# A change to a kernel

A Trainium2 kernel in raw Bass. Each change is traced through the code before it is run; then its result is given, and at the end why.

## The inputs

The reference program's inputs, by name, type and shape:

~~~text
x: float32 [50000, 160]
src: int32 [25000]
dst: int32 [25000]
edge_attr_10: float32 [25000, 10]
edge_attr_16: float32 [25000, 16]
edge_attr_4: float32 [25000, 4]
edge_attr_8: float32 [25000, 8]
node_vec1: float32 [50000, 1]
node_vec1_n2: float32 [50000, 1]
node_vec1_n3: float32 [50000, 1]
L0_gnn_W_sc_s: float32 [64, 64]
L0_gnn_W_sc_v: float32 [32, 32]
L0_gnn_W1_s: float32 [64, 64]
L0_gnn_W1_v: float32 [32, 32]
L0_gnn_W2_s: float32 [96, 64]
L0_gnn_W2_v: float32 [96, 32]
L0_gnn_W3: float32 [96, 1]
L0_gnn_fcW1: float32 [8, 64]
L0_gnn_fcW2: float32 [64, 192]
L1_gnn_W_si0: float32 [64, 64]
L1_gnn_W_si1: float32 [32, 32]
L1_gnn_W_l1_0: float32 [64, 64]
L1_gnn_W_l1_1: float32 [32, 32]
L1_gnn_W_l2_00: float32 [64, 64]
L1_gnn_W_l2_10: float32 [32, 64]
L1_gnn_W_l2_01: float32 [64, 32]
L1_gnn_W_l2_11: float32 [32, 32]
L1_gnn_W_fc1: float32 [10, 100]
L1_gnn_W_fc2: float32 [100, 192]
L2_gnn_Wfc1: float32 [16, 64]
L2_gnn_Wfc2: float32 [64, 192]
L2_gnn_Wsc0: float32 [64, 64]
L2_gnn_Wsc1: float32 [32, 32]
L2_gnn_Wl1_0: float32 [64, 64]
L2_gnn_Wl1_1: float32 [32, 32]
L2_gnn_Wl2_s: float32 [96, 64]
L2_gnn_Wl2_v: float32 [96, 32]
L2_gnn_Wa: float32 [96, 1]
L3_gnn_Ws_sc_a: float32 [64, 64]
L3_gnn_Wv_sc_a: float32 [32, 32]
L3_gnn_Ws_sc_c: float32 [64, 64]
L3_gnn_Wv_sc_c: float32 [32, 32]
L3_gnn_Ws_l1_a: float32 [64, 64]
L3_gnn_Wv_l1_a: float32 [32, 32]
L3_gnn_Ws_l1_c: float32 [64, 64]
L3_gnn_Wv_l1_c: float32 [32, 32]
L3_gnn_W_fc1: float32 [10, 100]
L3_gnn_W_fc2: float32 [100, 192]
L3_gnn_Ws_l2_a: float32 [96, 96]
L3_gnn_Wv_l2_a: float32 [96, 96]
L3_gnn_Ws_l2_c: float32 [96, 96]
L3_gnn_Wv_l2_c: float32 [96, 96]
L3_gnn_Ws_l3: float32 [96, 64]
L3_gnn_Wv_l3: float32 [96, 32]
~~~

## The kernel

This version passes the check below. Parts that the changes do not touch are left out, as marked.

~~~python
import numpy as np
import concourse.bass as bass
from concourse import mybir
from contextlib import ExitStack
N_NODES, N_EDGES = 50000, 25000
S, V = 64, 32
F = S + 3 * V
XW = F + 4
CH = 128
P = 128
BT = 4
NBLK = 100
NP = NBLK * BT * P
NPAIR = 98
NT = 2 * NPAIR
EP = NT * P
EA = 38
RING = 8
TRING = 4
SQRT_LAG = [2, 2, 2, 3]
APPLY_LAG = [4, 3, 3, 4]
STORE_LAG = [5, 4, 4, 5]
A_LEAD = [5, 2, 2, 2]
QUAD = 4
NRING = 8
XGR = 4
AW = 2 + F
AW3 = 2 * F
MW = 24
XC = 4 + 2 * F + 4 + 2 * 30
EA_AT = 2 * F + 8
W1C = 2 * F
SCC = BT * F + S
MR = 2 + S + V
FAR = 262144.0
R3 = float(1.0 / np.sqrt(3.0))
C_S, C_X = float(np.sin(np.pi / 8.0)), float(np.cos(np.pi / 8.0))
EPS = 1e-5
SORT_COLS = 784
ZN = 3240
TWO_PI_HI = 6.28125
TWO_PI_LO = float(2 * np.pi - 6.28125)
GUESS = float(0x5f3759df)
ROUND = 12582912.0
r = lambda n: float(1.0 / np.sqrt(float(n)))
LAYERS = [
# ... lines 47 to 55 left out
NAMES = [
# ... lines 57 to 67 left out
PACKED = [L["hid"] == 64 for L in LAYERS]
FC1C = [P if PACKED[l] else 2 * P for l in range(4)]
FC2C = [384 if PACKED[l] else 192 for l in range(4)]
WAT, WCOLS = [], 0
for l, L in enumerate(LAYERS):
    at = {}
    for key, width in (('fc1', FC1C[l]), ('fc2', FC2C[l]), ('w1', W1C * L["groups"])):
        at[key] = WCOLS
# ... lines 76 to 78 left out
SC_ALL = sum(SCC * m["groups"] for m in LAYERS)
L2_AT, W2_AT, SMALL = 0, 480, 480 + 3 * AW
def laid_out(w):
    main = np.zeros((P, WCOLS), np.float32)
    small = np.zeros((P, SMALL), np.float32)
    self_rows = np.zeros((P, SC_ALL), np.float32)
    for l, L in enumerate(LAYERS):
        n, at, G = NAMES[l], WAT[l], L["groups"]
# ... lines 87 to 120 left out
    return main, small, self_rows
def back(k, turn, lag, ring=RING):
    return (k - lag) % ring, turn + (k - lag) // ring
def steps(eng, first, last, steady, body, ring=RING):
    lo, hi = steady
    for q in range(first, lo):
        body(q, q % ring, q // ring)
    with eng.Fori(0, (hi - lo) // ring) as i:
        for k in range(ring):
            body(i * ring + (lo + k), k, i + lo // ring)
    for q in range(hi, last):
        body(q, q % ring, q // ring)
def within(q, lo, hi):
    return lo <= q < hi if isinstance(q, int) else True
def wait(eng, sem, value):
    if isinstance(value, int) and value <= 0:
        return
    eng.wait_ge(sem, value)
def alone(eng, passed):
    eng.sem_inc(passed, 1)
def build(nc, nodes, front, back_rows, gate_rows, pairs, eattr, main, small, self_rows, mark_rows, out):
    f32, i32 = mybir.dt.float32, mybir.dt.int32
    ALU, ACT, AX = mybir.AluOpType, mybir.ActivationFunctionType, mybir.AxisListType
    ctx = ExitStack()
    with ctx:
        def sb(name, shape, dt=f32):
            return ctx.enter_context(nc.sbuf_tensor(name, shape, dt))
        def sem(name):
            return ctx.enter_context(nc.semaphore(name))
        def sems(name, n):
            return [sem(f"{name}{i}") for i in range(n)]
        xtab = [nodes] + [nc.dram_tensor(f"x_after_{l}", (NP, F), f32, kind="Internal").ap() for l in range(3)]
        agg = nc.dram_tensor("aggregates", (NP, AW), f32, kind="Internal").ap()
        rec_pairs = nc.dram_tensor("sorted_pairs", (EP, 2), i32, kind="Internal").ap()
        rec_attr = nc.dram_tensor("sorted_attr", (EP, EA), f32, kind="Internal").ap()
        dst_row = nc.dram_tensor("sorted_dst", (1, EP), f32, kind="Internal").ap()
        dst_row0 = nc.dram_tensor("given_dst", (1, EP), f32, kind="Internal").ap()
        same_all = sb("same_all", [P, EP])
        meta_all = sb("meta_all", [P, NPAIR, MW])
# ... lines 160 to 165 left out
        ident = sb("ident", [P, P])
# ... lines 167 to 169 left out
        zeros = sb("zeros", [P, 324])
# ... lines 171 to 185 left out
        arena = sb("arena", [P, NRING * BT * (F + AW)])
# ... lines 187 to 207 left out
        of_extra = sb("of_extra", [P, 2])
        def part(a, n, rows=NPAIR):
            return arena[0:rows, a:a + n]
        pairs0 = part(0, 512).bitcast(i32)
# ... lines 212 to 231 left out
        sort_s = arena[:, 6932:6948]
        sort_pair = arena[:, 6948:6950].bitcast(i32)
        sort_attr = arena[:, 6952:6952 + EA]
        attr_rows = same_all[0:NPAIR, 4096:4096 + 256 * EA]
        raw = nT[:, :, :].rearrange("p b c -> p (b c)")[:, 0:SMALL]
        l2_rows = arena[:, 6990:6990 + 4 * MR]
        two_banks = [ctx.enter_context(nc.psum_tensor(f"bank{i}", [P, 1024], f32)) for i in range(4)]
        bank = [two_banks[i // 2][:, (i % 2) * 512:(i % 2) * 512 + 512] for i in range(8)]
        passed = {e: sem(f"passed_{e}") for e in ("sp", "gp", "pe", "dve", "act")}
        filled = sem("filled")
        given_in = sem("given_in")
        viol_ready, viol_summed, flag_ready = sem("viol_ready"), sem("viol_summed"), sem("flag_ready")
        dcol_turned = sem("dcol_turned")
        copied, sort_dma, pos_ready, sort_io, sort_chain = (sem("copied"), sem("sort_dma"), sem("pos_ready"),
                                                            sem("sort_io"), sem("sort_chain"))
        ranks_free = sem("ranks_free")
        bcast_in, scattered, iota_ready = sem("bcast_in"), sem("scattered"), sem("iota_ready")
        records_ready = sem("records_ready")
        rows_blank = sem("rows_blank")
        rows_in, attr_in0, weights_in, gates_in = sem("rows_in"), sem("attr_in0"), sem("weights_in"), sem("gates_in")
        ident_ready, ident_a = sem("ident_ready"), sem("ident_a")
        chain = sem("chain")
        fields_ready, fields_turned = sem("fields_ready"), sem("fields_turned")
        l2_turned, l2_copied, l2_product = sem("l2_turned"), sem("l2_copied"), sem("l2_product")
        dst_out, dst_in, weights_ready, same_ready = sem("dst_out"), sem("dst_in"), sem("weights_ready"), sem("same_ready")
        dst_in_first = sem("dst_in_first")
        meta_ready = sem("meta_ready")
        CHAIN_DST = 7
        blank_ready = sem("blank_ready")
        zeroed = sem("zeroed")
        marks_kept = sem("marks_kept")
        marks_in, index_ready, count_kept, count_chain, dst_ready = sems("marks_in", XGR), sem("index_ready"), sem("count_kept"), sem("count_chain"), sem("dst_ready")
        extra_gated, tot_summed = sem("extra_gated"), sem("tot_summed")
# ... lines 265 to 275 left out
        TRIG_OPS, ROOT_OPS = 7, 12
# ... lines 277 to 288 left out
        EDGE_STEADY = (RING, 96)
        FIRST_STEADY = (2 * RING, 96)
        NODE_STEADY = (NRING, 96)
        LOADS_STEADY = (NRING, 88)
        def edge_count(l, q):
            return q + (l * NPAIR + 1)
        def slot_count(l, k, turn):
            return turn + (l * slot_uses[k] + 1)
        def given_count(l, k, turn):
            return turn * (RING // XGR) + (k // XGR + l * len(range(k % XGR, NPAIR, XGR)) + 1)
        def node_count(l, b):
            return b + (l * NBLK + 1)
        node_uses = [len(range(k, NBLK, NRING)) for k in range(NRING)]
        def node_slot(l, k, turn):
            return turn + (l * node_uses[k] + 1)
        def bank_of(G, k, j):
            if G == 2:
                return bank[4 + j], 0
            return (bank[4 + 2 * (k % 2)], j * F) if j < 3 else (bank[5 + 2 * (k % 2)], 0)
        block = ctx.enter_context(nc.Block())
        flat = lambda ap: ap.rearrange("e c -> (e c)")
        pair_rows = lambda ap: ap.rearrange("(q e) c -> q (e c)", q=NPAIR)
        def edge_rows_before(ap):
            return flat(ap)[510:510 + 512 * (NPAIR - 1)].rearrange("(q c) -> q c", c=512)
        @block.sync
        def _(sp):
            sp.dma_start(pairs0, pair_rows(pairs)).then_inc(given_in, 16)
            sp.wait_ge(filled, 1)
            sp.dma_start(prev0[1:NPAIR, :], edge_rows_before(pairs)).then_inc(given_in, 16)
            sp.dma_start(prev0[0:1, 2:512], pair_rows(pairs)[0:1, 0:510]).then_inc(given_in, 16)
            sp.wait_ge(records_ready, 1)
            sp.wait_ge(rows_blank, 1)
            sp.dma_start(pairs1, pair_rows(rec_pairs)).then_inc(rows_in, 16)
            sp.dma_start(prev1[1:NPAIR, :], edge_rows_before(rec_pairs)).then_inc(rows_in, 16)
            sp.dma_start(prev1[0:1, 2:512], pair_rows(rec_pairs)[0:1, 0:510]).then_inc(rows_in, 16)
            sp.dma_start(next1[0:NPAIR - 1, :], pair_rows(rec_pairs)[1:NPAIR, 0:2]).then_inc(rows_in, 16)
            sp.dma_start(attr_rows, pair_rows(rec_attr)).then_inc(attr_in0, 16)
            sp.wait_ge(chain, CHAIN_DST)
            sp.dma_start(dst_row.rearrange("o (q e) -> (o q) e", q=NPAIR), dst1).then_inc(dst_out, 16)
            sp.wait_ge(dst_out, 16)
            sp.wait_ge(meta_ready, 1)
            piece = EP // 7
            def bring_dst(c, landed):
                sp.dma_start(same_all[:, c * piece:(c + 1) * piece], dst_row[:, c * piece:(c + 1) * piece].to_broadcast([P, piece]))\
                    .then_inc(landed, 16)
            bring_dst(6, dst_in_first)
            for l in range(4):
                L = LAYERS[l]
                def edge_loads(q, k, turn):
                    if within(q, 0, NPAIR):
# ... lines 339 to 350 left out
                                     ea[:, bass.ds(pair, 1), :, L["at"]:L["at"] + L["rad"]]
                                     .rearrange("p o t c -> p (o t) c")).then_inc(ea_in[k % XGR], 16)
                        if l == 0 and isinstance(q, int) and RING - 1 <= q < RING + 5:
                            if q == RING - 1:
                                sp.wait_ge(zeroed, 64)
                            bring_dst(5 - (q - (RING - 1)), dst_in)
                if l == 0:
                    sp.wait_ge(meta_ready, 1)
                else:
                    sp.wait_ge(sc_ready, 2 * NBLK * l)
                sp.dma_start(sc[l], self_rows[:, WAT[l]['sc']:WAT[l]['sc'] + SCC * L["groups"]]).then_inc(sc_in, 16)
                if l == 2:
                    sp.wait_ge(dst_ready, 1)
                steps(sp, 0, NPAIR, EDGE_STEADY if l else FIRST_STEADY, edge_loads)
                if l == 0:
                    sp.dma_start(gate_all[:, :], gate_rows).then_inc(gates_in, 16)
                xrows = xtab[l].rearrange("(b p t) c -> b p (t c)", p=P, t=BT)
                arows = agg.rearrange("(b p t) c -> b p (t c)", p=P, t=BT)
# ... lines 369 to 372 left out
                def aggregate_load(b, k):
                    at = b if isinstance(b, int) else sp.snap(b)
                    if l in (0, 3):
                        wait(sp, x_added, b + ({0: 1, 3: NBLK + 1}[l] - NRING) if not isinstance(b, int) or b >= NRING else 0)
                    elif not isinstance(b, int) or b >= NRING:
                        wait(sp, sc_ready, 2 * (b + (l * NBLK + 1 - NRING)))
                    alone(sp, passed["sp"])
                    sp.dma_start(an[:, k].rearrange("p t c -> p (t c)"),
                                 arows[bass.ds(at, 1)].rearrange("o p c -> (o p) c")).then_inc(a_in[k], 16)
                def node_loads(b, k, turn):
                    if isinstance(b, int) and b == 0:
                        for n in range(A_LEAD[l]):
                            aggregate_load(n, n)
                    at = b if isinstance(b, int) else sp.snap(b)
                    wait(sp, stored[k], node_slot(l, k, turn - 1) * 16)
                    alone(sp, passed["sp"])
                    sp.dma_start(xn[:, k], xrows[bass.ds(at, 1)].rearrange("o p c -> (o p) c")).then_inc(x_in[k], 16)
                    if within(b, 0, NBLK - A_LEAD[l]):
                        aggregate_load(b + A_LEAD[l], (k + A_LEAD[l]) % NRING)
                steps(sp, 0, NBLK, NODE_STEADY if l else LOADS_STEADY, node_loads, NRING)
            for k in range(NRING):
                sp.wait_ge(stored[k], 16 * 4 * node_uses[k])
        @block.gpsimd
        def _(gp):
            gp.memset(ident[:, :], 0.0).then_inc(ident_a, 1)
            gp.wait_ge(ident_a, 1)
            gp.affine_select(out=ident[:, :], in_=ident[:, :], compare_op=ALU.not_equal, fill=1.0, base=0,
                             pattern=[[-1, P]], channel_multiplier=1).then_inc(ident_ready, 1)
            gp.dma_start(rec_pairs.rearrange("(q e) c -> q (e c)", q=P), pairs.rearrange("(q e) c -> q (e c)", q=P)).then_inc(copied, 16)
            gp.dma_start(rec_attr.rearrange("(q e) c -> q (e c)", q=P), eattr.rearrange("(q e) c -> q (e c)", q=P)).then_inc(copied, 16)
            gp.wait_ge(copied, 32)
            gp.wait_ge(flag_ready, 1)
            unsorted = gp.value_load(flag, min_val=0, max_val=1)
            with gp.If(unsorted > 0):
                gp.iota(sort_a.bitcast(i32), pattern=[[1, SORT_COLS]], base=0, channel_multiplier=0).then_inc(iota_ready, 1)
                gp.iota(sort_s[:, 0:1].bitcast(i32), pattern=[[0, 1]], base=0, channel_multiplier=1).then_inc(iota_ready, 1)
                gp.dma_start(dst_row0.rearrange("o (q e) -> (o q) e", q=NPAIR), dst0).then_inc(sort_dma, 16)
                gp.wait_ge(sort_dma, 16)
                gp.wait_ge(zeroed, 64)
                gp.dma_start(same_all[:, :].rearrange("p (a n) -> p a n", n=EP // 4),
                             dst_row0.rearrange("o (a n) -> o a n", n=EP // 4).to_broadcast([P, 4, EP // 4])).then_inc(bcast_in, 16)
                gp.sem_inc(ranks_free, 1)
                with gp.Fori(0, NT) as t:
                    gp.dma_start(sort_pair, pairs[bass.ds(t * P, P), :]).then_inc(sort_io, 16)
                    gp.dma_start(sort_attr, eattr[bass.ds(t * P, P), :]).then_inc(sort_io, 16)
                    gp.wait_ge(sort_io, t * 32 + 32)
                    gp.wait_ge(pos_ready, t + 1)
                    alone(gp, passed["gp"])
                    at = bass.IndirectOffsetOnAxis(ap=sort_s[:, 8:9].bitcast(i32), axis=0)
                    gp.indirect_dma_start(rec_pairs, at, sort_pair, None).then_inc(scattered, 16)
                    gp.indirect_dma_start(rec_attr, at, sort_attr, None).then_inc(scattered, 16)
                    gp.wait_ge(scattered, t * 32 + 32)
                    gp.sem_inc(ranks_free, 1)
            gp.engine_nop().then_inc(records_ready, 1)
            gp.wait_ge(meta_ready, 1)
            for l in range(4):
                def edge_moves(q, k, turn):
                    if within(q, 0, NPAIR):
# ... lines 431 to 435 left out
                        for t in range(2):
                            at = bass.IndirectOffsetOnAxis(ap=meta[:, k, t:t + 1].bitcast(i32), axis=0)
                            if l == 0:
                                gp.indirect_dma_start(xg[:, k % XGR, t * XW:(t + 1) * XW], None, (front, back_rows)[t], at).then_inc(gathered[k], 16)
                            else:
                                gp.indirect_dma_start(xg[:, k % XGR, 4 + t * F:4 + (t + 1) * F], None, xtab[l], at).then_inc(gathered[k], 16)
                    if within(q, 6, NPAIR + 6):
                        kk, tt = back(k, turn, 6)
                        if l == 0 and isinstance(q, int) and q == 6:
                            gp.wait_ge(zeroed, 64)
                        if l < 3:
                            gp.wait_ge(tot_out, edge_count(l, q - 6))
                        else:
# ... lines 449 to 459 left out
                def bring_gates(b, k):
                    at = b * (BT * 3)
                    if not isinstance(b, int):
                        at = gp.snap(at)
                    wait(gp, y_sum, node_count(l, b + 1 - NRING))
                    alone(gp, passed["gp"])
                    gp.tensor_copy(attr[:, k:k + 2].rearrange("p r t c -> p (r t c)"), gate_all[:, bass.ds(at, 2 * BT * 3)])\
                        .then_inc(attr_copied, 2)
                def angle_step(n, b, k, turn):
# ... lines 469 to 484 left out
                    elif n == 2:
                        after(1)
                        gp.tensor_scalar(turns, angle, float(0.5 / np.pi), ROUND, ALU.mult, ALU.add).then_inc(pool_chain, QUAD)
                    elif n == 3:
                        after(2)
# ... lines 490 to 502 left out
                def make_gates(b, k):
                    four = slice(k, k + QUAD)
                    wait(gp, y_sum, b + (QUAD - NRING))
                    gp.wait_ge(sin_ready, b + QUAD)
                    alone(gp, passed["gp"])
                    for n in range(2):
                        last = gp.tensor_tensor(gates[:, four, :, n], waves[:, four, n], attr[:, four, :, 0], ALU.mult)
                    last.then_inc(gates_ready, QUAD)
# ... lines 511 to 526 left out
                def gate_and_add(b, k, turn):
# ... lines 528 to 530 left out
                    def angle_steps(*which):
                        if within(b, 0, NBLK - QUAD):
                            for n in which:
                                angle_step(n, *coming)
# ... lines 535 to 544 left out
                    x = xn[:, k].rearrange("p (t c) -> p t c", t=BT)
                    gp.tensor_tensor(row, row, gates[:, k, :, 0:1].to_broadcast([P, BT, F]), ALU.mult).then_inc(gated, 1)
                    angle_steps(*((), (1,), (4,), ())[part])
                    gp.wait_ge(gated, b + 1)
# ... lines 549 to 575 left out
                def node_moves(b, k, turn):
                    if l and k % 2 == 0 and within(b, 0, NBLK):
                        bring_gates(b, k)
                    if l == 0:
                        gate_and_add(b, k, turn)
                    if l == 1:
                        bring_marks(b, k, turn)
                    if l == 3:
                        add_both(b, k, turn)
                steps(gp, 0, NBLK + (0, NPAIR + XGR - NBLK, 0, APPLY_LAG[3])[l], NODE_STEADY, node_moves, NRING)
        @block.tensor
        def _(pe):
            pe.wait_ge(ident_ready, 1)
            pe.wait_ge(viol_ready, 1)
            nc.tensor.matmul(bank[0][0:1, 0:1], viol, ones[0:NPAIR, 0:1], start=True, stop=True).then_inc(viol_summed, 1)
            for t in range(2):
                last = nc.tensor.transpose(bank[1][:, t * NPAIR:(t + 1) * NPAIR], dst0[:, t * P:(t + 1) * P],
                                           ident[0:NPAIR, 0:NPAIR])
            last.then_inc(dcol_turned, 1)
            pe.wait_ge(fields_ready, 1)
            pe.wait_ge(attr_in0, 16)
            rows = attr_rows.rearrange("q (t e c) -> q t e c", t=2, c=EA)
            cols = [f[:, t * P:(t + 1) * P] for f in (src1, idx1, dst1, carry1) for t in range(2)]
            cols += [rows[:, t, :, c] for t in range(2) for c in range(4)]
            for n, c in enumerate(cols):
                o = (n % 4) * NPAIR
                last = nc.tensor.transpose(bank[2 + n // 4][:, o:o + NPAIR], c, ident[0:NPAIR, 0:NPAIR])
            last.then_inc(fields_turned, 1)
            o = L2_AT
            pe.wait_ge(weights_in, 32)
            for j in range(4):
                last = nc.tensor.transpose(bank[6][0:96, 96 * j:96 * j + 96], raw[0:96, o + 96 * j:o + 96 * j + 96],
                                           ident[0:96, 0:96])
            last.then_inc(l2_turned, 1)
            pe.wait_ge(l2_copied, 1)
            for j in range(4):
                a, b = (384, 448) if j < 2 else (448, 480)
                at = (0, 64, 128, 160)[j]
                last = nc.tensor.matmul(bank[7][0:MR, at:at + b - a], l2_rows[0:96, MR * j:MR * (j + 1)],
                                        raw[0:96, o + a:o + b], start=True, stop=True)
            last.then_inc(l2_product, 1)
            pe.wait_ge(weights_ready, 1)
            pe.wait_ge(meta_ready, 1)
            for l in range(4):
                L = LAYERS[l]
                G = L["groups"]
# ... lines 622 to 709 left out
                def node_products(b, k, turn):
# ... lines 711 to 726 left out
                    if G == 1:
                        A, B = bank[4 + 2 * (kk % 2)], bank[5 if l == 0 else 5 + 2 * (kk % 2)]
                        fresh = l == 0
                        def last_tile():
                            if not fresh:
                                mm(B[:, 0:F], ident[:, :], an[:, kk, 3, 2:AW], start=True, stop=False)
                            mm(B[:, 0:F], turned_x[4], sc[l][:, 3 * F + S:4 * F + S], start=fresh, stop=False)
                            mm(B[:, 0:S], turned_x[3], sc[l][:, 3 * F:3 * F + S], start=False, stop=True).then_inc(sc_ready, 1)
# ... lines 735 to 750 left out
                    else:
                        two = lambda ap, n: ap.rearrange("p (g c) -> p g c", c=n)
                        W = two(sc[l], SCC)
                        def product(j, lo, hi, c, at, **flags):
                            return mm(two(bank[4 + j][:, 0:2 * F], F)[:, :, lo:hi], turned_x[c], W[:, :, at:at + hi - lo], **flags)
# ... lines 756 to 773 left out
        def _(act):
            act.dma_start(weights[:, :], main).then_inc(weights_in, 16)
            act.dma_start(raw, small).then_inc(weights_in, 16)
            act.wait_ge(blank_ready, 1)
            zrows = flat(agg).rearrange("(p c m n) -> c p m n", p=P, m=5, n=ZN)
            for c in range(4):
                act.dma_start(zrows[c], same_all[:, None, 0:ZN].to_broadcast([P, 5, ZN])).then_inc(zeroed, 16)
            act.wait_ge(meta_ready, 1)
            act.wait_ge(weights_ready, 1)
            for l in range(4):
                L = LAYERS[l]
                G = L["groups"]
                tb = [bank[4], bank[7]] if G == 1 else [bank[7], bank[7]]
                def edge_copies(q, k, turn):
                    k2 = k % 2
                    has_new, has_old = within(q, 0, NPAIR), within(q, 2, NPAIR + 2)
                    if has_new:
                        act.wait_ge(turned, edge_count(l, q))
                        wait(act, f_ready, edge_count(l, q - 2))
                        nc.scalar.activation(xT[:, k2, :], bank[0][:, 0:3 * P], ACT.Copy).then_inc(turned_out, 1)
                    if has_old:
                        act.wait_ge(summed[1], edge_count(l, q - 2))
                        wait(act, tot_ready[1], edge_count(l, q - 3))
                        nc.scalar.activation(aggT[:, 1, :], bank[6][0:MR, :], ACT.Copy).then_inc(summed_out[1], 1)
                    if has_new:
                        act.wait_ge(h_ready, edge_count(l, q))
                        wait(act, w_ready, edge_count(l, q - 2))
                        width = FC1C[l]
                        nc.scalar.activation(hT[:, k2, 0:width], bank[1][:, 0:width],
                                             ACT.Silu if L["silu"] else ACT.Relu, scale=L["hs"]).then_inc(h_act, 1)
                    def totals(t):
                        kk, tt = back(k, turn, 2)
                        act.wait_ge(tot_ready[t], edge_count(l, q - 2))
                        nc.scalar.activation(w2[l][0:1, 1 - t, :], tb[t][0:1, 0:aw[l]], ACT.Copy).then_inc(carried[1 - t], 1)
                        if t == 1 and (l or within(q, 6, NPAIR + 6)):
                            k6, t6 = back(k, turn, 6)
                            wait(act, spread[k6], slot_count(l, k6, t6) * 32)
                        if l == 1 and (not isinstance(q, int) or q >= 6):
                            act.wait_ge(count_kept, q - 5)
                        if l < 2:
                            last = nc.scalar.activation(tot[:, kk % TRING, t, 0:AW], tb[t][:, 0:AW], ACT.Copy)
                        elif l == 2:
                            nc.scalar.activation(of_extra[:, t:t + 1], tb[t][:, 0:1], ACT.Copy,
                                                 scale=meta[:, kk, 18 + 3 * t:19 + 3 * t]).then_inc(extra_gated, 1)
                            act.wait_ge(extra_gated, 2 * q - (2 + t))
                            alone(act, passed["act"])
                            last = nc.scalar.activation(tot[:, kk % TRING, t, 2:AW], tb[t][:, 2:AW], ACT.Copy,
                                                        scale=of_extra[:, t:t + 1])
                        else:
                            for g in range(2):
                                last = nc.scalar.activation(tot[:, kk % TRING, t, 2 + g * F:2 + (g + 1) * F], tb[t][:, g * F:(g + 1) * F],
                                                            ACT.Copy, scale=meta[:, kk, 19 + 3 * t + g:20 + 3 * t + g])
                        last.then_inc(tot_out if t == 0 else carried_tot, 1)
                    if has_old:
                        totals(1)
                    if has_new and G == 2:
                        act.wait_ge(f_ready, edge_count(l, q))
                        wait(act, msg_ready, edge_count(l, q - 2))
                        for t in range(2):
                            last = nc.scalar.activation(fsum[:, k2, t, :], bank[3 + t][:, 0:F], ACT.Copy,
                                                        scale=meta[:, k, 14 + 2 * t:15 + 2 * t])
                        last.then_inc(fa_out, 1)
                    if has_old:
                        totals(0)
                steps(act, 0, NPAIR + 2, EDGE_STEADY, edge_copies)
                def sines(b, k):
                    four = slice(k, k + QUAD)
                    act.wait_ge(trig_ready, b + QUAD)
                    wait(act, gates_ready, b + (QUAD - NRING))
                    nc.scalar.activation(trig[:, four, 0], trig[:, four, 5], ACT.Abs).then_inc(abs_ready, QUAD)
                    nc.scalar.activation(waves[:, four, 0, :], trig[:, four, 5], ACT.Sin)
                    act.wait_ge(abs_ready, b + QUAD)
                    nc.scalar.activation(waves[:, four, 1, :], trig[:, four, 0], ACT.Sin, scale=-1.0,
                                         bias=half_pi[:, :]).then_inc(sin_ready, QUAD)
# ... lines 848 to 893 left out
        def _(dve):
            count = [0]
            def link(ins):
                count[0] += 1
                ins.then_inc(chain, 1)
                dve.wait_ge(chain, count[0])
            nc.vector.memset(same_all[:, 0:ZN], 0.0).then_inc(blank_ready, 1)
            nc.vector.memset(prev0, -1)
            nc.vector.memset(ones[:, :], 1.0)
            nc.vector.memset(half_pi[:, :], float(np.pi / 2))
            nc.vector.memset(eps[:, :], EPS)
            link(nc.vector.memset(zeros[:, :], 0.0))
# ... lines 906 to 909 left out
            link(nc.vector.memset(meta_all[:, :, 14:MW], 0.0))
            dve.wait_ge(given_in, 48)
            nc.vector.tensor_copy(dst0, pairs0.rearrange("q (e c) -> q e c", c=2)[:, :, 1])
            link(nc.vector.tensor_copy(prv0, prev0.rearrange("q (e c) -> q e c", c=2)[:, :, 1]))
            link(nc.vector.tensor_tensor(less0, dst0, prv0, ALU.is_lt))
            nc.vector.tensor_reduce(viol, less0, AX.X, ALU.max).then_inc(viol_ready, 1)
            dve.wait_ge(viol_summed, 1)
            nc.vector.tensor_scalar(flag, bank[0][0:1, 0:1], 0.5, None, ALU.is_gt).then_inc(flag_ready, 1)
            dve.wait_ge(dcol_turned, 1)
            link(nc.vector.tensor_copy(dcol0.rearrange("p q t -> p t q"),
                                       bank[1][:, 0:2 * NPAIR].rearrange("p (t q) -> p t q", t=2)))
            dve.wait_ge(flag_ready, 1)
            unsorted = dve.value_load(flag, min_val=0, max_val=1)
            with dve.If(unsorted > 0):
# ... lines 924 to 930 left out
                CH = EP // SORT_COLS
# ... lines 932 to 934 left out
                    def then(ins, at):
                        ins.then_inc(sort_chain, 1)
                        dve.wait_ge(sort_chain, at)
                        alone(dve, passed["dve"])
# ... lines 939 to 971 left out
            nc.vector.tensor_tensor(carry1[:, 127:128], dst1[:, 127:128], dst1[:, 128:129], ALU.is_equal)
            link(nc.vector.tensor_tensor(carry1[:, 255:256], dst1[:, 255:256], nxt1, ALU.is_equal))
            dve.engine_nop().then_inc(fields_ready, 1)
            dve.wait_ge(fields_turned, 1)
            four = lambda b: b[:, 0:4 * NPAIR].rearrange("p (f q) -> p f q", f=4)
            by_field = lambda ap: ap.rearrange("p q f -> p f q")
            nc.vector.tensor_copy(by_field(meta_all[:, :, 0:4].bitcast(i32)), four(bank[2]))
# ... lines 979 to 982 left out
            link(nc.vector.tensor_copy(by_field(meta_all[:, :, 10:14]), four(bank[5])))
            dve.engine_nop().then_inc(meta_ready, 1)
            dve.wait_ge(weights_in, 32)
            scaled = lambda to, of, c: nc.vector.tensor_scalar(to, of, float(c), None, ALU.mult)
# ... lines 987 to 999 left out
                        scaled(w2[l][:, t, 0:1], raw[0:MR, o:o + 1], L["extra"])
                        scaled(w2[l][:, t, 1:2], raw[0:MR, o + 1:o + 2], 1.0)
                        scaled(w2[l][:, t, 2:AW], raw[0:MR, o + 2:o + AW], L["conv"])
            dve.wait_ge(l2_turned, 1)
            nc.vector.tensor_copy(l2_rows[0:96, :].rearrange("p (j c) -> p j c", j=4)[:, :, 1:97],
                                  bank[6][0:96, 0:384].rearrange("p (j c) -> p j c", j=4)).then_inc(l2_copied, 1)
            dve.wait_ge(l2_product, 1)
            c = LAYERS[3]["conv"]
            for t in range(2):
                by_group = lambda ap: ap.rearrange("p (g c) -> p g c", g=2)
# ... lines 1010 to 1015 left out
            for l in range(4):
                L = LAYERS[l]
                G = L["groups"]
                def scale_self():
                    dve.wait_ge(sc_in, 16 * (l + 1))
                    for g in range(G):
                        for t in range(BT):
                            o = g * SCC + t * F
                            s_end = o + (2 * S if t == 3 else S)
                            in_place(sc[l][:, o:s_end], L["sc"])
                            last = in_place(sc[l][:, s_end:s_end + 3 * V], L["scv"])
                    last.then_inc(sc_scaled, 1)
                def edge_vectors(q, k, turn):
# ... lines 1029 to 1031 left out
                    if l == 0 and within(q, 0, NPAIR):
# ... lines 1033 to 1035 left out
                        for t in (1, 0):
                            tile = (NPAIR - 1 - q) * 2 + t
                            cols = same_all[:, tile * P:(tile + 1) * P] if isinstance(q, int) else same_all[:, bass.ds(tile * P, P)]
                            of = dflat[:, tile:tile + 1] if isinstance(q, int) else dflat[:, bass.ds(tile, 1)]
                            nc.vector.tensor_scalar(cols, cols, of, None, ALU.is_equal).then_inc(same_ready, 1)
                    if within(q, 2, NPAIR + 2):
                        dve.wait_ge(summed[0], edge_count(l, q - 2))
# ... lines 1043 to 1111 left out
                def node_vectors(b, k, turn):
# ... lines 1113 to 1119 left out
                    R = rstd[:, ka:ka + 2, :]
# ... lines 1121 to 1147 left out
                    def inverse():
                        if l and within(b, late, NBLK + late):
                            dve.wait_ge(std_ready, b + ((l - 1) * NBLK + 1 - late))
                            nc.vector.reciprocal(rstd[:, ki, :], std[:, ki, :]).then_inc(rstd_ready, 1)
                    def negated_mean():
                        if l and within(b, late, NBLK + late):
                            dve.wait_ge(rstd_ready, b + ((l - 1) * NBLK + 1 - late))
                            stt(out=shift[:, ki, :], in0=mv[:, ki, :, 0], scalar=-1.0, in1=rstd[:, ki, :],
                                op0=ALU.mult, op1=ALU.mult).then_inc(shift_ready, 1)
# ... lines 1157 to 1184 left out
                    def statistics(ks):
                        for j in range(BT):
                            last = nc.vector.bn_stats(stats[:, ks % 2, j, :], xn[:, ks, j * F:(j + 1) * F])
                            if j == BT - 1:
                                last.then_inc(stats_ready, 1)
                            root()
                            if j == 0:
                                inverse()
                            if j == 2:
                                negated_mean()
                    def moments(ks):
                        for j in range(BT):
                            last = nc.vector.bn_aggr(mv[:, ks, j, :], stats[:, ks % 2, j, :])
                            if j == BT - 1:
                                last.then_inc(mv_ready, 1)
                            root(2 if j == BT - 1 else 1)
# ... lines 1201 to 1231 left out
                    def then(ins):
                        done[0] += 1
                        ins.then_inc(count_chain, 1)
                        dve.wait_ge(count_chain, done[0])
# ... lines 1236 to 1244 left out
def kernel(**inputs):
# ... lines 1246 to 1248 left out
    rows = lambda n, fill=0: np.full((n, 1), fill)
# ... lines 1250 to 1254 left out
    nodes, front, back_rows = below(x), below(np.concatenate([wide, x], axis=1)), below(np.concatenate([x, wide], axis=1))
    gate_rows = below(marks).reshape(NBLK, P, BT * 3).transpose(1, 0, 2).reshape(P, NBLK * BT * 3)
    main, small, self_rows = laid_out(a)
    pad = EP - N_EDGES
    pairs = np.stack([np.concatenate([a["src"], np.zeros(pad, np.int32)]),
                      np.concatenate([a["dst"], np.full(pad, N_NODES, np.int32)])], axis=1)
    eattr = np.concatenate([a["edge_attr_4"], a["edge_attr_8"], a["edge_attr_10"], a["edge_attr_16"]], axis=1)
    eattr = np.concatenate([eattr, np.zeros((pad, EA), np.float32)], axis=0)
    arrays = {"nodes": nodes, "front": front, "back_rows": back_rows, "gate_rows": gate_rows, "pairs": pairs, "eattr": eattr,
              "main": main, "small": small, "self_rows": self_rows, "mark_rows": below(wide)}
    arrays = {n: np.ascontiguousarray(v) for n, v in arrays.items()}
    nc = bacc.Bacc("TRN2", target_bir_lowering=False, num_devices=1)
    given = {n: nc.dram_tensor(n, v.shape, mybir.dt.from_np(v.dtype), kind="ExternalInput").ap()
             for n, v in arrays.items()}
    out = nc.dram_tensor("out", (NP, F), mybir.dt.float32, kind="ExternalOutput").ap()
    build(nc, given["nodes"], given["front"], given["back_rows"], given["gate_rows"], given["pairs"],
          given["eattr"], given["main"], given["small"], given["self_rows"], given["mark_rows"], out)
    got = run_bass_kernel_spmd(nc, [arrays], core_ids=[0])
    back_to = np.argsort(feature)
    return np.ascontiguousarray(got.results[0]["out"][:N_NODES][:, back_to])
~~~

## The check

Each version is built for the chip and then run in the instruction-level simulator with its race detector on. The run must end, and the outputs must be finite and agree with the reference within bounds. A version can fail by a data race, a semaphore race, a deadlock, NaN or inf, wrong values, a read of memory that it has not written, or a refusal by the build. The simulator fills memory that was never written with NaN and refuses most reads of bytes that still belong to an earlier tile.

## Change 1, to the kernel above

~~~diff
--- before.py
+++ after.py
@@ -37,7 +37,8 @@
 C_S, C_X = float(np.sin(np.pi / 8.0)), float(np.cos(np.pi / 8.0))
 EPS = 1e-5
 SORT_COLS = 784
-ZN = 3240
+ZN, ZRUNS = 2592, 25
+Z_FIRST, Z_OPEN, Z_PER_PAIR = 12, 3, 3
 TWO_PI_HI = 6.28125
 TWO_PI_LO = float(2 * np.pi - 6.28125)
 GUESS = float(0x5f3759df)
@@ -138,7 +139,7 @@
     eng.wait_ge(sem, value)
 def alone(eng, passed):
     eng.sem_inc(passed, 1)
-def build(nc, nodes, front, back_rows, gate_rows, pairs, eattr, main, small, self_rows, mark_rows, out):
+def build(nc, nodes, front, back_rows, gate_rows, pairs, first4, eattr, main, small, self_rows, mark_rows, out):
     f32, i32 = mybir.dt.float32, mybir.dt.int32
     ALU, ACT, AX = mybir.AluOpType, mybir.ActivationFunctionType, mybir.AxisListType
     ctx = ExitStack()
@@ -153,6 +154,7 @@
         agg = nc.dram_tensor("aggregates", (NP, AW), f32, kind="Internal").ap()
         rec_pairs = nc.dram_tensor("sorted_pairs", (EP, 2), i32, kind="Internal").ap()
         rec_attr = nc.dram_tensor("sorted_attr", (EP, EA), f32, kind="Internal").ap()
+        rec_first4 = nc.dram_tensor("sorted_first4", (EP, 4), f32, kind="Internal").ap()
         dst_row = nc.dram_tensor("sorted_dst", (1, EP), f32, kind="Internal").ap()
         dst_row0 = nc.dram_tensor("given_dst", (1, EP), f32, kind="Internal").ap()
         same_all = sb("same_all", [P, EP])
@@ -232,7 +234,8 @@
         sort_s = arena[:, 6932:6948]
         sort_pair = arena[:, 6948:6950].bitcast(i32)
         sort_attr = arena[:, 6952:6952 + EA]
-        attr_rows = same_all[0:NPAIR, 4096:4096 + 256 * EA]
+        attr_rows = same_all[0:NPAIR, 4096:4096 + 256 * 4]
+        blank = arena[:, 7424:7424 + ZN]
         raw = nT[:, :, :].rearrange("p b c -> p (b c)")[:, 0:SMALL]
         l2_rows = arena[:, 6990:6990 + 4 * MR]
         two_banks = [ctx.enter_context(nc.psum_tensor(f"bank{i}", [P, 1024], f32)) for i in range(4)]
@@ -241,24 +244,24 @@
         filled = sem("filled")
         given_in = sem("given_in")
         viol_ready, viol_summed, flag_ready = sem("viol_ready"), sem("viol_summed"), sem("flag_ready")
-        dcol_turned = sem("dcol_turned")
         copied, sort_dma, pos_ready, sort_io, sort_chain = (sem("copied"), sem("sort_dma"), sem("pos_ready"),
                                                             sem("sort_io"), sem("sort_chain"))
         ranks_free = sem("ranks_free")
         bcast_in, scattered, iota_ready = sem("bcast_in"), sem("scattered"), sem("iota_ready")
         records_ready = sem("records_ready")
         rows_blank = sem("rows_blank")
+        attr_moved = sem("attr_moved")
         rows_in, attr_in0, weights_in, gates_in = sem("rows_in"), sem("attr_in0"), sem("weights_in"), sem("gates_in")
-        ident_ready, ident_a = sem("ident_ready"), sem("ident_a")
+        ident_ready = sem("ident_ready")
         chain = sem("chain")
-        fields_ready, fields_turned = sem("fields_ready"), sem("fields_turned")
-        l2_turned, l2_copied, l2_product = sem("l2_turned"), sem("l2_copied"), sem("l2_product")
+        fields_ready, cols_turned = sem("fields_ready"), sem("cols_turned")
+        l2_done, l2_copied = sem("l2_done"), sem("l2_copied")
         dst_out, dst_in, weights_ready, same_ready = sem("dst_out"), sem("dst_in"), sem("weights_ready"), sem("same_ready")
         dst_in_first = sem("dst_in_first")
         meta_ready = sem("meta_ready")
         CHAIN_DST = 7
         blank_ready = sem("blank_ready")
-        zeroed = sem("zeroed")
+        zeroed = sems("zeroed", Z_OPEN)
         marks_kept = sem("marks_kept")
         marks_in, index_ready, count_kept, count_chain, dst_ready = sems("marks_in", XGR), sem("index_ready"), sem("count_kept"), sem("count_chain"), sem("dst_ready")
         extra_gated, tot_summed = sem("extra_gated"), sem("tot_summed")
@@ -322,11 +325,10 @@
             sp.dma_start(prev1[1:NPAIR, :], edge_rows_before(rec_pairs)).then_inc(rows_in, 16)
             sp.dma_start(prev1[0:1, 2:512], pair_rows(rec_pairs)[0:1, 0:510]).then_inc(rows_in, 16)
             sp.dma_start(next1[0:NPAIR - 1, :], pair_rows(rec_pairs)[1:NPAIR, 0:2]).then_inc(rows_in, 16)
-            sp.dma_start(attr_rows, pair_rows(rec_attr)).then_inc(attr_in0, 16)
+            sp.dma_start(attr_rows, pair_rows(rec_first4)).then_inc(attr_in0, 16)
             sp.wait_ge(chain, CHAIN_DST)
             sp.dma_start(dst_row.rearrange("o (q e) -> (o q) e", q=NPAIR), dst1).then_inc(dst_out, 16)
             sp.wait_ge(dst_out, 16)
-            sp.wait_ge(meta_ready, 1)
             piece = EP // 7
             def bring_dst(c, landed):
                 sp.dma_start(same_all[:, c * piece:(c + 1) * piece], dst_row[:, c * piece:(c + 1) * piece].to_broadcast([P, piece]))\
@@ -351,11 +353,10 @@
                                      ea[:, bass.ds(pair, 1), :, L["at"]:L["at"] + L["rad"]]
                                      .rearrange("p o t c -> p (o t) c")).then_inc(ea_in[k % XGR], 16)
                         if l == 0 and isinstance(q, int) and RING - 1 <= q < RING + 5:
-                            if q == RING - 1:
-                                sp.wait_ge(zeroed, 64)
                             bring_dst(5 - (q - (RING - 1)), dst_in)
                 if l == 0:
                     sp.wait_ge(meta_ready, 1)
+                    sp.wait_ge(attr_moved, 16)
                 else:
                     sp.wait_ge(sc_ready, 2 * NBLK * l)
                 sp.dma_start(sc[l], self_rows[:, WAT[l]['sc']:WAT[l]['sc'] + SCC * L["groups"]]).then_inc(sc_in, 16)
@@ -394,12 +395,13 @@
                 sp.wait_ge(stored[k], 16 * 4 * node_uses[k])
         @block.gpsimd
         def _(gp):
-            gp.memset(ident[:, :], 0.0).then_inc(ident_a, 1)
-            gp.wait_ge(ident_a, 1)
+            gp.memset(ident[:, :], 0.0).then_inc(ident_ready, 1)
+            gp.wait_ge(ident_ready, 1)
             gp.affine_select(out=ident[:, :], in_=ident[:, :], compare_op=ALU.not_equal, fill=1.0, base=0,
                              pattern=[[-1, P]], channel_multiplier=1).then_inc(ident_ready, 1)
             gp.dma_start(rec_pairs.rearrange("(q e) c -> q (e c)", q=P), pairs.rearrange("(q e) c -> q (e c)", q=P)).then_inc(copied, 16)
-            gp.dma_start(rec_attr.rearrange("(q e) c -> q (e c)", q=P), eattr.rearrange("(q e) c -> q (e c)", q=P)).then_inc(copied, 16)
+            gp.dma_start(rec_first4.rearrange("(q e) c -> q (e c)", q=P), first4.rearrange("(q e) c -> q (e c)", q=P)).then_inc(copied, 16)
+            gp.dma_start(rec_attr.rearrange("(q e) c -> q (e c)", q=P), eattr.rearrange("(q e) c -> q (e c)", q=P)).then_inc(attr_moved, 16)
             gp.wait_ge(copied, 32)
             gp.wait_ge(flag_ready, 1)
             unsorted = gp.value_load(flag, min_val=0, max_val=1)
@@ -408,7 +410,7 @@
                 gp.iota(sort_s[:, 0:1].bitcast(i32), pattern=[[0, 1]], base=0, channel_multiplier=1).then_inc(iota_ready, 1)
                 gp.dma_start(dst_row0.rearrange("o (q e) -> (o q) e", q=NPAIR), dst0).then_inc(sort_dma, 16)
                 gp.wait_ge(sort_dma, 16)
-                gp.wait_ge(zeroed, 64)
+                gp.wait_ge(attr_moved, 16)
                 gp.dma_start(same_all[:, :].rearrange("p (a n) -> p a n", n=EP // 4),
                              dst_row0.rearrange("o (a n) -> o a n", n=EP // 4).to_broadcast([P, 4, EP // 4])).then_inc(bcast_in, 16)
                 gp.sem_inc(ranks_free, 1)
@@ -420,8 +422,9 @@
                     alone(gp, passed["gp"])
                     at = bass.IndirectOffsetOnAxis(ap=sort_s[:, 8:9].bitcast(i32), axis=0)
                     gp.indirect_dma_start(rec_pairs, at, sort_pair, None).then_inc(scattered, 16)
+                    gp.indirect_dma_start(rec_first4, at, sort_attr[:, 0:4], None).then_inc(scattered, 16)
                     gp.indirect_dma_start(rec_attr, at, sort_attr, None).then_inc(scattered, 16)
-                    gp.wait_ge(scattered, t * 32 + 32)
+                    gp.wait_ge(scattered, t * 48 + 48)
                     gp.sem_inc(ranks_free, 1)
             gp.engine_nop().then_inc(records_ready, 1)
             gp.wait_ge(meta_ready, 1)
@@ -442,7 +445,8 @@
                     if within(q, 6, NPAIR + 6):
                         kk, tt = back(k, turn, 6)
                         if l == 0 and isinstance(q, int) and q == 6:
-                            gp.wait_ge(zeroed, 64)
+                            for n in range(Z_OPEN):
+                                gp.wait_ge(zeroed[n], 16 * len(range(n, ZRUNS, Z_OPEN)))
                         if l < 3:
                             gp.wait_ge(tot_out, edge_count(l, q - 6))
                         else:
@@ -585,35 +589,35 @@
                 steps(gp, 0, NBLK + (0, NPAIR + XGR - NBLK, 0, APPLY_LAG[3])[l], NODE_STEADY, node_moves, NRING)
         @block.tensor
         def _(pe):
-            pe.wait_ge(ident_ready, 1)
+            pe.wait_ge(ident_ready, 2)
             pe.wait_ge(viol_ready, 1)
             nc.tensor.matmul(bank[0][0:1, 0:1], viol, ones[0:NPAIR, 0:1], start=True, stop=True).then_inc(viol_summed, 1)
             for t in range(2):
                 last = nc.tensor.transpose(bank[1][:, t * NPAIR:(t + 1) * NPAIR], dst0[:, t * P:(t + 1) * P],
                                            ident[0:NPAIR, 0:NPAIR])
-            last.then_inc(dcol_turned, 1)
+            last.then_inc(cols_turned, 1)
             pe.wait_ge(fields_ready, 1)
             pe.wait_ge(attr_in0, 16)
-            rows = attr_rows.rearrange("q (t e c) -> q t e c", t=2, c=EA)
+            rows = attr_rows.rearrange("q (t e c) -> q t e c", t=2, c=4)
             cols = [f[:, t * P:(t + 1) * P] for f in (src1, idx1, dst1, carry1) for t in range(2)]
             cols += [rows[:, t, :, c] for t in range(2) for c in range(4)]
             for n, c in enumerate(cols):
                 o = (n % 4) * NPAIR
                 last = nc.tensor.transpose(bank[2 + n // 4][:, o:o + NPAIR], c, ident[0:NPAIR, 0:NPAIR])
-            last.then_inc(fields_turned, 1)
+            last.then_inc(cols_turned, 1)
             o = L2_AT
             pe.wait_ge(weights_in, 32)
             for j in range(4):
                 last = nc.tensor.transpose(bank[6][0:96, 96 * j:96 * j + 96], raw[0:96, o + 96 * j:o + 96 * j + 96],
                                            ident[0:96, 0:96])
-            last.then_inc(l2_turned, 1)
+            last.then_inc(l2_done, 1)
             pe.wait_ge(l2_copied, 1)
             for j in range(4):
                 a, b = (384, 448) if j < 2 else (448, 480)
                 at = (0, 64, 128, 160)[j]
                 last = nc.tensor.matmul(bank[7][0:MR, at:at + b - a], l2_rows[0:96, MR * j:MR * (j + 1)],
                                         raw[0:96, o + a:o + b], start=True, stop=True)
-            last.then_inc(l2_product, 1)
+            last.then_inc(l2_done, 1)
             pe.wait_ge(weights_ready, 1)
             pe.wait_ge(meta_ready, 1)
             for l in range(4):
@@ -775,9 +779,13 @@
             act.dma_start(weights[:, :], main).then_inc(weights_in, 16)
             act.dma_start(raw, small).then_inc(weights_in, 16)
             act.wait_ge(blank_ready, 1)
-            zrows = flat(agg).rearrange("(p c m n) -> c p m n", p=P, m=5, n=ZN)
-            for c in range(4):
-                act.dma_start(zrows[c], same_all[:, None, 0:ZN].to_broadcast([P, 5, ZN])).then_inc(zeroed, 16)
+            zrows = flat(agg).rearrange("(p r n) -> r p n", p=P, n=ZN)
+            def clear(run):
+                act.dma_start(zrows[run], blank).then_inc(zeroed[run % Z_OPEN], 16)
+            act.wait_ge(given_in, 48)
+            for run in range(Z_FIRST):
+                wait(act, zeroed[run % Z_OPEN], 16 * (run // Z_OPEN))
+                clear(run)
             act.wait_ge(meta_ready, 1)
             act.wait_ge(weights_ready, 1)
             for l in range(4):
@@ -787,6 +795,10 @@
                 def edge_copies(q, k, turn):
                     k2 = k % 2
                     has_new, has_old = within(q, 0, NPAIR), within(q, 2, NPAIR + 2)
+                    if l == 0 and isinstance(q, int) and q < RING:
+                        at = Z_FIRST + Z_PER_PAIR * q
+                        for run in range(at, min(at + Z_PER_PAIR, ZRUNS)):
+                            clear(run)
                     if has_new:
                         act.wait_ge(turned, edge_count(l, q))
                         wait(act, f_ready, edge_count(l, q - 2))
@@ -897,8 +909,8 @@
                 count[0] += 1
                 ins.then_inc(chain, 1)
                 dve.wait_ge(chain, count[0])
-            nc.vector.memset(same_all[:, 0:ZN], 0.0).then_inc(blank_ready, 1)
             nc.vector.memset(prev0, -1)
+            nc.vector.memset(blank, 0.0).then_inc(blank_ready, 1)
             nc.vector.memset(ones[:, :], 1.0)
             nc.vector.memset(half_pi[:, :], float(np.pi / 2))
             nc.vector.memset(eps[:, :], EPS)
@@ -915,7 +927,7 @@
             nc.vector.tensor_reduce(viol, less0, AX.X, ALU.max).then_inc(viol_ready, 1)
             dve.wait_ge(viol_summed, 1)
             nc.vector.tensor_scalar(flag, bank[0][0:1, 0:1], 0.5, None, ALU.is_gt).then_inc(flag_ready, 1)
-            dve.wait_ge(dcol_turned, 1)
+            dve.wait_ge(cols_turned, 1)
             link(nc.vector.tensor_copy(dcol0.rearrange("p q t -> p t q"),
                                        bank[1][:, 0:2 * NPAIR].rearrange("p (t q) -> p t q", t=2)))
             dve.wait_ge(flag_ready, 1)
@@ -972,7 +984,7 @@
             nc.vector.tensor_tensor(carry1[:, 127:128], dst1[:, 127:128], dst1[:, 128:129], ALU.is_equal)
             link(nc.vector.tensor_tensor(carry1[:, 255:256], dst1[:, 255:256], nxt1, ALU.is_equal))
             dve.engine_nop().then_inc(fields_ready, 1)
-            dve.wait_ge(fields_turned, 1)
+            dve.wait_ge(cols_turned, 2)
             four = lambda b: b[:, 0:4 * NPAIR].rearrange("p (f q) -> p f q", f=4)
             by_field = lambda ap: ap.rearrange("p q f -> p f q")
             nc.vector.tensor_copy(by_field(meta_all[:, :, 0:4].bitcast(i32)), four(bank[2]))
@@ -1000,10 +1012,10 @@
                         scaled(w2[l][:, t, 0:1], raw[0:MR, o:o + 1], L["extra"])
                         scaled(w2[l][:, t, 1:2], raw[0:MR, o + 1:o + 2], 1.0)
                         scaled(w2[l][:, t, 2:AW], raw[0:MR, o + 2:o + AW], L["conv"])
-            dve.wait_ge(l2_turned, 1)
+            dve.wait_ge(l2_done, 1)
             nc.vector.tensor_copy(l2_rows[0:96, :].rearrange("p (j c) -> p j c", j=4)[:, :, 1:97],
                                   bank[6][0:96, 0:384].rearrange("p (j c) -> p j c", j=4)).then_inc(l2_copied, 1)
-            dve.wait_ge(l2_product, 1)
+            dve.wait_ge(l2_done, 2)
             c = LAYERS[3]["conv"]
             for t in range(2):
                 by_group = lambda ap: ap.rearrange("p (g c) -> p g c", g=2)
@@ -1260,14 +1272,15 @@
                       np.concatenate([a["dst"], np.full(pad, N_NODES, np.int32)])], axis=1)
     eattr = np.concatenate([a["edge_attr_4"], a["edge_attr_8"], a["edge_attr_10"], a["edge_attr_16"]], axis=1)
     eattr = np.concatenate([eattr, np.zeros((pad, EA), np.float32)], axis=0)
-    arrays = {"nodes": nodes, "front": front, "back_rows": back_rows, "gate_rows": gate_rows, "pairs": pairs, "eattr": eattr,
+    first4 = np.concatenate([a["edge_attr_4"], np.zeros((pad, 4), np.float32)], axis=0)
+    arrays = {"first4": first4, "nodes": nodes, "front": front, "back_rows": back_rows, "gate_rows": gate_rows, "pairs": pairs, "eattr": eattr,
               "main": main, "small": small, "self_rows": self_rows, "mark_rows": below(wide)}
     arrays = {n: np.ascontiguousarray(v) for n, v in arrays.items()}
     nc = bacc.Bacc("TRN2", target_bir_lowering=False, num_devices=1)
     given = {n: nc.dram_tensor(n, v.shape, mybir.dt.from_np(v.dtype), kind="ExternalInput").ap()
              for n, v in arrays.items()}
     out = nc.dram_tensor("out", (NP, F), mybir.dt.float32, kind="ExternalOutput").ap()
-    build(nc, given["nodes"], given["front"], given["back_rows"], given["gate_rows"], given["pairs"],
+    build(nc, given["nodes"], given["front"], given["back_rows"], given["gate_rows"], given["pairs"], given["first4"],
           given["eattr"], given["main"], given["small"], given["self_rows"], given["mark_rows"], out)
     got = run_bass_kernel_spmd(nc, [arrays], core_ids=[0])
     back_to = np.argsort(feature)
~~~

### Trace

1. The diff, hunk by hunk.
 - Constants: `ZN` 3240 becomes 2592, with `ZRUNS` 25, `Z_FIRST` 12, `Z_OPEN` 3, `Z_PER_PAIR` 3.
 - `build` gains `first4`; a DRAM table `rec_first4` (EP, 4) appears.
 - `attr_rows` shrinks to 1024 columns of `same_all`; `blank` is `arena[:, 7424:10016]`.
 - Semaphores: `dcol_turned`/`fields_turned` merge into `cols_turned`, `l2_turned`/`l2_product` into `l2_done`, `ident_a` into `ident_ready`; `attr_moved` is new; `zeroed` becomes three.
 - SP: `attr_rows` loads from `rec_first4`; a `meta_ready` wait and a `zeroed` wait go; an `attr_moved` wait arrives.
 - GpSimd: a `first4` copy on `copied`, the `rec_attr` copy on `attr_moved`, a third scatter per tile, and new waits.
 - PE: merged semaphore names and `c=4`.
 - ACT: 25 clears from `blank`, 12 early and 13 among the first pairs.
 - DVE: the memset moves to `blank`; waits are renamed.
 - Host: the `first4` array and its argument.

2. Coverage of the clear. NP = 100·4·128 = 51200 and AW = 162, so `agg` holds 8294400 words, 64800 per partition row of the view. 25·2592 = 64800. `"(p r n) -> r p n"` gives r = 25, and `zrows[run]` is [128, 2592], as is `blank`. Runs 0 to 11 come from the first loop. In `edge_copies`, q = 0 gives 12–14, q = 1 gives 15–17, q = 2 gives 18–20, q = 3 gives 21–23, and q = 4 gives `range(24, 25)`. At q = 5 the range is (27, 25), empty. `EDGE_STEADY` starts at 8, so q = 0..7 are Python ints. Every run is issued once.

3. Counts on `zeroed`. Runs 0–2 wait for nothing. Run 3 waits for `zeroed[0]` at 16, and run 11 for `zeroed[2]` at 48, so one DMA is open on each semaphore throughout the first loop. Runs 12–24 are issued without a wait, so several may be open on one semaphore. Can a wait pass on mixed increments? The Trainium skill's page on DMA warns that two transfers in flight sharing a semaphore can satisfy an intermediate count. After run 12 the only printed waiter is GpSimd at q = 6, for `16 * len(range(n, 25, 3))`: 144, 128, 128. These are the full totals of 9, 8 and 8 DMAs, so no subset meets them.

4. Does that GpSimd wait deadlock with ACT? Run 24 is issued at the top of ACT's q = 4. To arrive there ACT passes q = 0..3, whose printed waits in layer 0 are on PE results for early pairs. The `spread` wait in `totals` begins at `within(q, 6, ...)`, and in layer 0 an earlier index gives no positive count. GpSimd issues gathers 0 to 6 before its wait at q = 6. No printed wait of ACT before q = 4 needs a scatter. The cycle does not exist.

5. Space of `blank`. F = 160, so the arena is 8·4·322 = 10304 words, and 10016 fits. `l2_rows` ends at 6990 + 4·98 = 7382, below 7424; `sort_attr` ends at 6990. Some `part` definitions are left out and are not guessed at. DVE writes `blank` once, with `.then_inc(blank_ready, 1)`, and ACT waits for that, so no unwritten byte is read. `act.wait_ge(given_in, 48)` is met by the three SP loads; they depend on DVE's `filled`, not on ACT.

6. Reuse of `blank`. The arena size, 32·(F + AW), is that of `xn` and `an` together, so `aggregate_load` may overwrite this range, while layer 0 clears run among early edges. What orders the two? SP's lines 369–372 before `aggregate_load` are left out. GpSimd waits for all 25 clears before its first scatter at q = 6, so any completion of a scatter is later than every read of `blank`. An `an` load must follow the scatters to read `agg`, a requirement that the change does not alter. The printed code shows no earlier overwrite.

7. `same_all` without the old waits. SP now issues `bring_dst(6)` before `meta_ready`, writing columns 21504..25087. `attr_rows` is 4096..5119, inside piece 1 (3584..7167). No overlap. In the sort branch GpSimd broadcasts over all of `same_all`; its ranks feed `pos_ready`, GpSimd waits for each `t + 1` before `records_ready`, and SP waits for `records_ready` first. `dst_row` is read after `dst_out` 16. Piece 1 arrives at q = 11, behind SP's `meta_ready` wait, which follows DVE's `cols_turned` 2 and so the PE reads of `attr_rows`. The dropped `zeroed` wait guarded `same_all` as the zero source; `blank` has that role now.

8. The split attribute copies. `copied` still totals 32: pairs and `first4`. `rec_attr` is on `attr_moved`. Does a reader of `rec_attr` run early? SP waits for `attr_moved` 16 before the layer 0 `edge_loads`. In the sort branch GpSimd waits for it before its loop, so the scatter to `rec_attr` cannot meet the copy. SP then reads scattered rows behind `records_ready`. The scatter to `rec_first4` follows `copied` 32.

9. Third scatter. Each trip adds 48 to `scattered`: t = 0 waits for 48, t = 97 for 4704, t = 195 for 9408. All three complete before `ranks_free` and the next trip's writes of `sort_pair` and `sort_attr`. `sort_attr[:, 0:4]` holds the first four columns of `eattr`, which are `edge_attr_4`, the same as `first4`.

10. Shapes. 25088/98 = 256 edges, times 4 = 1024 columns, matching `attr_rows`. The PE view is t = 2, e = 128, c = 4, and each transposed column is [98, 128]. The old code read columns 0..3 of each record, so values agree.

11. Merged semaphores. `ident_ready`: the memset gives 1, GpSimd waits for 1, `affine_select` gives 2, PE waits for 2. `cols_turned`: PE's second increment follows `fields_ready`, which DVE raises after its wait for 1. `l2_done`: the second follows `l2_copied`, which DVE raises after its wait for 1. Neither first wait can be met by the second increment. The number of `link` calls is unchanged, so `CHAIN_DST` = 7 keeps its meaning. Semaphores lost are `dcol_turned`, `ident_a` and one of the L2 pair; gained are `attr_moved` and two of `zeroed`. The total is unchanged.

12. Host order: the signature has `pairs, first4, eattr`, and the call passes `given["pairs"], given["first4"], given["eattr"]`. `first4` is padded to EP rows with `pad` zero rows.

13. No fault was found. The riskiest new access is the set of late ACT reads of `blank` in the arena; `gp.wait_ge(zeroed[n], 16 * len(range(n, ZRUNS, Z_OPEN)))` before the first scatter closes it for anything behind a scatter. The remaining doubt is in left-out arena definitions and SP's lines 369–372. The forecast is a pass.

Verdict before the run: it passes the check (chance of passing: 86 in 100).

### Result

The version passed the check. It also gave the right result on a Trainium2 chip.

## Why change 1 passed

A near version failed with a semaphore race:

~~~text
SemaphoreRace: Activation (I-11085) waits for semaphore $142 zeroed >= 16, which can be met by Activation (I-11081) (incremented it to 16) and also by Activation (I-11083) (incremented it to 48): on hardware the wait may pass after either.
~~~

From that version to this one (the hunks that bear on the fault; 11 others are left out):

~~~diff
--- before.py
+++ after.py
@@ -263,5 +262,5 @@
         CHAIN_DST = 7
         blank_ready = sem("blank_ready")
-        zeroed = sem("zeroed")
+        zeroed = sems("zeroed", Z_OPEN)
         marks_kept = sem("marks_kept")
         marks_in, index_ready, count_kept, count_chain, dst_ready = sems("marks_in", XGR), sem("index_ready"), sem("count_kept"), sem("count_chain"), sem("dst_ready")
@@ -447,5 +446,6 @@
                         kk, tt = back(k, turn, 6)
                         if l == 0 and isinstance(q, int) and q == 6:
-                            gp.wait_ge(zeroed, 16 * ZRUNS)
+                            for n in range(Z_OPEN):
+                                gp.wait_ge(zeroed[n], 16 * len(range(n, ZRUNS, Z_OPEN)))
                         if l < 3:
                             gp.wait_ge(tot_out, edge_count(l, q - 6))
@@ -782,8 +782,8 @@
             zrows = flat(agg).rearrange("(p r n) -> r p n", p=P, n=ZN)
             def clear(run):
-                act.dma_start(zrows[run], blank).then_inc(zeroed, 16)
+                act.dma_start(zrows[run], blank).then_inc(zeroed[run % Z_OPEN], 16)
             act.wait_ge(given_in, 48)
             for run in range(Z_FIRST):
-                wait(act, zeroed, 16 * (run + 1 - Z_OPEN))
+                wait(act, zeroed[run % Z_OPEN], 16 * (run // Z_OPEN))
                 clear(run)
             act.wait_ge(meta_ready, 1)
~~~

The easiest place to break was the throttle in the early clears, where three DMAs into `agg` are open at once and completions need not follow issue order. The near version counted all of them on one `zeroed` and waited for `16 * (run + 1 - Z_OPEN)`. Run 3 then waits for 16 while runs 0, 1 and 2 are all in flight, so any of them, or a mix of their partial counts, can meet it. The message names such a pair: the wait in I-11085, met by I-11081 (to 16) or I-11083 (to 48); likely runs 0 and 2.

Here `clear` increments `zeroed[run % Z_OPEN]`, and the loop waits for `16 * (run // Z_OPEN)`. Run 3 waits for 16 on `zeroed[0]`, which only run 0 has raised; run 11 waits for 48 on `zeroed[2]`, the full total of runs 2, 5 and 8. Runs 12 to 24 share semaphores without a throttle, but they follow every throttle wait on ACT, and GpSimd waits for the full totals 144, 128 and 128. The rule comes from the message and from the DMA page: an intermediate count of a semaphore shared by transfers in flight together does not tell which transfer landed. In the near version an early pass would only open more clears, since its final wait took the full total; harm on a chip was not run.

The trace in hindsight. The forecast was right. Step 3 decided it: each throttle wait demands the full total of what its semaphore has been given, and the final waits demand 144, 128 and 128. Step 5 is false in "they depend on DVE's `filled`": the first of the three `given_in` loads is issued before `sp.wait_ge(filled, 1)`, so two of three depend on it; the line that raises `filled` is not printed. The conclusion there is unaffected. Step 4 rested partly on left-out PE and DVE lines, and steps 5 and 6 on left-out arena views and on the SP lines before `aggregate_load`. The simulator pass settles those doubts for the paths that ran on these inputs: no deadlock, no overlap of `blank` reported.

To carry over. When a change throttles several DMAs in flight through a semaphore, check for each wait that the awaited value is the full total of everything issued on that semaphore so far; a partial total is safe only where every increment left out of it is ordered after those it counts, and otherwise needs one semaphore per open slot.
